# A change to a kernel

A Trainium2 kernel in raw Bass. Each change is traced through the code before it is run; then its result is given, and at the end why.

## The inputs

From the reference program:

~~~python
kernel_name = 'mk_xattn_seq_d4_seqx_r8_4c3444'
~~~

The reference program's inputs, by name, type and shape:

~~~text
x: float32 [8, 128, 256]
ctx_2048: float32 [8, 128, 256]
mask_BxS2_ik0: int32 [8, 128]
mask_BxS2_bf1: bool [8, 128]
mask_Bx1x2048_bf1: bool [8, 1, 256]
L0_xattn_Wqkv0: float32 [3072, 128]
L0_xattn_Wqkv1: float32 [3072, 128]
L0_xattn_Winj0: float32 [3072, 128]
L0_xattn_Winj1: float32 [3072, 128]
L0_xattn_Wo: float32 [128, 1024]
L0_xattn_bo: float32 [128]
L0_xattn_r_w_bias: float32 [16, 64]
L1_xattn_q_w: float32 [256, 256]
L1_xattn_q_b: float32 [256]
L1_xattn_kv_w: float32 [256, 512]
L1_xattn_kv_b: float32 [512]
L1_xattn_out_w: float32 [256, 256]
L1_xattn_out_b: float32 [256]
L1_xattn_postnorm_w: float32 [256]
L1_xattn_mlp_w1: float32 [256, 1024]
L1_xattn_mlp_b1: float32 [1024]
L1_xattn_mlp_w2: float32 [1024, 256]
L1_xattn_mlp_b2: float32 [256]
L2_xattn_ln1_w: float32 [256]
L2_xattn_ln1_b: float32 [256]
L2_xattn_q_w: float32 [256, 256]
L2_xattn_q_b: float32 [256]
L2_xattn_k_w: float32 [256, 256]
L2_xattn_k_b: float32 [256]
L2_xattn_v_w: float32 [256, 256]
L2_xattn_v_b: float32 [256]
L2_xattn_cproj_w: float32 [256, 256]
L2_xattn_cproj_b: float32 [256]
L2_xattn_ln2_w: float32 [256]
L2_xattn_ln2_b: float32 [256]
L2_xattn_fc_w: float32 [256, 1024]
L2_xattn_fc_b: float32 [1024]
L2_xattn_proj_w: float32 [1024, 256]
L2_xattn_proj_b: float32 [256]
L3_xattn_Wq: float32 [128, 128]
L3_xattn_bq: float32 [128]
L3_xattn_Wk: float32 [128, 128]
L3_xattn_bk: float32 [128]
L3_xattn_Wv: float32 [128, 128]
L3_xattn_bv: float32 [128]
~~~

## The kernel

This version passes the check below. Parts that the changes do not touch are left out, as marked.

~~~python
from contextlib import ExitStack
import concourse.bass as bass
from concourse import mybir
from concourse.alu_op_type import AluOpType as ALU
F32 = mybir.dt.float32
BF16 = mybir.dt.bfloat16
I32 = mybir.dt.int32
U8 = mybir.dt.uint8
ACT = mybir.ActivationFunctionType
AX_X = mybir.AxisListType.X
P = 128
B = 8
D = 256
# ... lines 14 to 34 left out
def alone(L):
    return [(L, k, [(L, g, "T") for g in ts], [(L, *pair)] if pair else []) for k, (ts, pair) in ALONE.items()]
# ... lines 37 to 46 stand in the diff
LAST3 = alone(3)
# ... lines 48 to 50 left out
def mix_of(b):
    return FIRST if b < 0 else LAST3 if b == B - 1 else BOTH
# ... lines 53 to 59 stand in the diff
    def mix(b, start, stop):
        for L, k, middle, end in mix_of(b)[start:stop]:
# ... lines 62 to 66 left out
    def banks0(b, names):
        pv.extend((b, *name) for name in names)
# ... lines 69 to 78 stand in the diff
            units(b, EARLY)
            mix(b, 0, 2)
            banks0(b + 1, [("pv", 0)])
        banks0(b, [(2, 0), (2, 1)])
# ... lines 83 to 92 stand in the diff
MX_SEQ, SC_SEQ, PV_SEQ = sequences()
PV_AT = {use: n for n, use in enumerate(PV_SEQ)}
MX_AT = {unit: n for n, unit in enumerate(MX_SEQ)}
SC_AT = {unit: n for n, unit in enumerate(SC_SEQ)}
SHIFTS = [unit[:3] for unit in MX_SEQ if unit[3] == "T"]
# ... lines 98 to 113 stand in the diff
         "yT2": ("oT", 3, 3), "n0": ("X", 4, 3), "n1": ("X", 4, 4), "v3": ("v3", 1, 1), "w4": ("x3", 1, 1),
         "q3": ("Q3", 3, 3), "u0": ("U3", 2, 1), "u1": ("U3", 2, 2)}
TAKEN.update({u: ({"q": "Q0", "k": "K0", "v": "V0"}[u[0]], 4, int(u[-1]) + 1) for u in PROJ})
def build(nc, z_in, ctxT_in, ctx_in, mask1, mask2, mask3, w0, wo, w1qk, w1v, w1o, w1a, w1b,
          w2qkv, w2o, w2a, w2b, w3, cols_in, rows_in, ident_in, hmask_in, sel_in, out):
    with ExitStack() as stack:
        def sb(name, shape, dt=F32):
            return stack.enter_context(nc.sbuf_tensor(name, shape, dt))
        def ps(name):
            return stack.enter_context(nc.psum_tensor(name, [P, 512], F32))
        def sem(name):
            return stack.enter_context(nc.semaphore(name))
# ... lines 126 to 130 left out
        GP = [ps(f"GP{i}") for i in range(2)]
        W0 = sb("W0", [P, 6, 4, 512])
        WO = sb("WO", [P, 8, P])
        W1QK = sb("W1QK", [P, 2, 2, D])
        W1V = sb("W1V", [P, 2, D])
# ... lines 136 to 143 left out
        ident = sb("ident", [P, P])
        identb = sb("identb", [P, P], BF16)
        hmask = sb("hmask", [P, 4 + 4 + 2 + 128])
        spread = hmask[:, 10:138].rearrange("p (i c) -> p i c", i=2)
# ... lines 148 to 150 left out
        stat0 = sb("stat0", [P, 20])
# ... lines 152 to 155 left out
        Q3 = work[:, 8 * D:12 * D].rearrange("p (t l) -> p t l", l=D)
        X, T, G = (work[:, 1024 * i:1024 * i + 1024] for i in range(3))
        zP = sb("zP", [P, D])
        uP = sb("uP", [P, D])
        zR = sb("zR", [P, D])
        uC = sb("uC", [P, D])
        hT = sb("hT", [P, 2, D])
        Q0 = sb("Q0", [P, 8, D])
        K0 = sb("K0", [P, 8, D])
        A0a = sb("A0a", [P, 2, D])
        K0b = sb("K0b", [P, 2, 2, D], BF16)
        Qb = sb("Qb", [P, 2, 2 * D], BF16)
        Q12b = sb("Q12b", [P, 8, P], BF16)
        Q3b = sb("Q3b", [P, 4, D], BF16)
        V0 = sb("V0", [P, 2, 1024])
# ... lines 171 to 175 left out
        nmT0 = sb("nmT0", [P, 2, D], BF16)
# ... lines 177 to 183 stand in the diff
        V1 = sb("V1", [P, 2, 17 * 32])
# ... lines 185 to 192 left out
        res1 = sb("res1", [P, D])
# ... lines 194 to 205 stand in the diff
        m1col = sb("m1col", [P, 1], I32)
# ... lines 207 to 223 left out
        def A0(m):
            return A0b[:, 2 * m - 2:2 * m, :] if m else A0a[:]
        def col(name, i=0):
            return cols[:, COLS[name][0] + i:COLS[name][0] + i + 1]
# ... lines 228 to 232 left out
        (ld_proj, ld_cols, ld_par, ld_rows, ld_wo, ld_w1, ld_w2, ld_w3, ld_mlp, ld_ctx, ld_res, ld_msk, ld_c3,
         st_u3, st_out) = (sem(n) for n in (
             "ld_proj", "ld_cols", "ld_par", "ld_rows", "ld_wo", "ld_w1", "ld_w2", "ld_w3", "ld_mlp", "ld_ctx",
             "ld_res", "ld_msk", "ld_c3", "st_u3", "st_out"))
        const_p, const_v = sem("const_p"), sem("const_v")
        mx_full = [sem(f"mx_full{i}") for i in range(2)]
        gp_full = [sem(f"gp_full{i}") for i in range(2)]
# ... lines 240 to 250 stand in the diff
            sem("s_" + n) for n in ("res1", "res2", "xa", "ssq", "var", "pow", "xb", "oT", "X", "sq", "T", "th",
# ... lines 252 to 259 stand in the diff
            return isinstance(b, int) and b == B - 1
        class Order:
            def __init__(self, names, base, b):
                self.names, self.base, self.b = names, base, b
            def at(self, name):
                n = self.names.index(name)
                return n % 2, self.base + n // 2
            def bank_taken(self, name):
                n = self.names.index(name) - 2
                if n < 0 and self.b is None:
                    return None
                if n < 0:
                    name, k = (PROJ[n], 0) if is_first(self.b) else (BODY[n], self.b - 1)
                else:
                    name = self.names[n]
                    k = (0 if self.b is None else self.b + 1) if name in PROJ else self.b
                tile, per_batch, count = TAKEN[name]
                return by_tile[tile], per_batch * k + count
        by_tile = {"x0": s_x0,  "qs": s_qs, "K1": s_K1, "V1": s_V1,
                   "xa": s_xa, "oT": s_oT, "X": s_X, "K2": s_K2, "x1": s_x1, "V2": s_V2, "K3": s_K3,
                   "v3": s_v3, "x3": s_x3, "Q3": s_Q3, "U3": s_U3, "Q0": s_Q0, "K0": s_K0, "V0": s_V0}
        def order_of(b):
            return Order(LAST if is_last(b) else BODY, b * GP_N + len(PROJ) // 2, b)
# ... lines 283 to 299 left out
        def pv_bank(*use):
            return PV[PV_AT[use] % 2]
        def pv_bank_taken(*use):
            n = PV_AT[use] - 2
            if n < 0:
                return s_U0, 0
            b, kind, *which = PV_SEQ[n]
# ... lines 307 to 313 stand in the diff
        def wait(eng, s, value):
            if isinstance(value, int) and value <= 0:
                return
            eng.wait_ge(s, value)
        class Apart:
            def __init__(self, eng, scratch, s, per_batch):
                self.eng, self.scratch, self.s, self.per_batch = eng, scratch, s, per_batch
            def begin(self, b):
                self.b, self.n = b, 0
            def wait(self, *waits):
                for s, v in waits:
                    wait(self.eng, s, v)
                wait(self.eng, self.s, self.b * self.per_batch + self.n)
                self.eng.tensor_tensor(self.scratch, half[:], half[:], ALU.add).then_inc(self.s, 1)
                self.n += 1
            def end(self):
                assert self.n == self.per_batch, self.n
        class Chain:
            def __init__(self, eng, s, per_batch):
                self.eng, self.s, self.per_batch = eng, s, per_batch
            def begin(self, b):
                self.b, self.n = b, 0
            def step(self, instruction, apart=None):
                instruction.then_inc(self.s, 1)
                self.n += 1
                if apart is not None:
                    apart.wait((self.s, self.b * self.per_batch + self.n))
                else:
                    self.eng.wait_ge(self.s, self.b * self.per_batch + self.n)
            def end(self):
                assert self.n == self.per_batch, self.n
# ... lines 345 to 352 left out
        def _(sp):
# ... lines 354 to 371 left out
            for dst, src in ((W2QKV, w2qkv), (W2O, w2o)):
                sp.dma_start(dst[:], src).then_inc(ld_w2, 16)
            sp.dma_start(W3[:], w3).then_inc(ld_w3, 16)
            def store_batch(b):
                sp.wait_ge(s_o3, b + 1)
                sp.dma_start(out[b], C3[:, 3, :]).then_inc(st_out, 16)
            def load_inputs(b):
# ... lines 379 to 385 stand in the diff
                sp.dma_start(m1col[:], mask1[b].rearrange("o p -> p o")).then_inc(ld_msk, 16)
                sp.dma_start(m2row[:], mask2[b].to_broadcast([P, P])).then_inc(ld_msk, 16)
                sp.dma_start(m2col[:], mask2[b].rearrange("o p -> p o")).then_inc(ld_msk, 16)
                sp.dma_start(m3row[:], mask3[b].to_broadcast([P, D])).then_inc(ld_msk, 16)
# ... lines 390 to 397 left out
            def body(b):
# ... lines 399 to 408 left out
                for half in range(2):
# ... lines 410 to 413 left out
                    for q in range(3):
                        for g in (2 * half, 2 * half + 1):
                            src = scratch.rearrange("(s r) g i -> g s r i", r=32)[g][:, 8 * q:8 * q + 8, :]
                            sp.dma_start(C3[32 * g:32 * g + 32, q, :], src).then_inc(ld_c3, 16)
# ... lines 418 to 420 left out
            store_batch(B - 1)
# ... lines 422 to 439 stand in the diff
                            mm = pe.matmul(dst, W0[:, piece, 2 * s + 1, at:at + P], uP[:, s * P:s * P + P],
                                           start=False, stop=True)
                else:
                    w, s = divmod(i, 2)
                    pe.wait_ge(ld_w0[4 + w], 16)
# ... lines 445 to 451 stand in the diff
                    if L == 0:
                        pe.wait_ge(s_Qb, 4 * b + g + 1)
                    elif L < 3:
                        pe.wait_ge(s_Qxb, 4 * b + 2 * (L - 1) + g + 1)
                    elif g == 0:
                        pe.wait_ge(s_Q3b, b + 1)
# ... lines 458 to 585 left out
            def spread_out(b, m):
# ... lines 587 to 611 stand in the diff
                    pe.wait_ge(*shifts(b, 3, g))
                    if g % 2 == 0:
                        pe.wait_ge(s_Q3, 3 * b + (3 if g else 1))
# ... lines 615 to 628 left out
            def pv3(b, k):
# ... lines 630 to 637 left out
                if g % 2 == 0 and kc == 0:
                    pe.wait_ge(*o.bank_taken(name))
                for s in range(HG):
                    j, e = divmod(s, 2)
                    mm = pe.matmul(bank[32 * s:32 * s + 32, g % 2 * D:g % 2 * D + D],
                                   V3[:, kc, HG * g + s, :], Pr[:, (n + j) % 4, e * D:e * D + D],
                                   start=(kc == 0), stop=(kc == 1), skip_group_check=True)
                    if e:
# ... lines 646 to 656 stand in the diff
                    if (L, k) == (3, 0):
                        for name in entry(b):
# ... lines 659 to 665 stand in the diff
                    for name in middle:
                        unit(*name)
                    if i:
                        before, at = mix[i - 1][:2]
                        if before == 0:
# ... lines 671 to 679 stand in the diff
            def mix_end(b):
# ... lines 681 to 701 stand in the diff
                def scores(c, kc):
                    n = SC_AT[b, L, 2 * (halves * c + kc)]
                    if kc == 0:
                        pe.wait_ge(*shifts(b, L, c))
                        pe.wait_ge(s_Qx, 4 * b + 2 * (L - 1) + c + 1)
                    for t in range(4):
                        for r in range(2):
                            half = slice(64 * r, 64 * r + 64)
                            if t == 0:
# ... lines 711 to 748 left out
            def maxima0(b):
# ... lines 750 to 759 stand in the diff
                    for s, v in ready:
                        pe.wait_ge(s, v)
                    return GP[bank], gp_full[bank]
                def transpose_pair(name, src, ready):
                    g, full = begin(name, ready)
# ... lines 765 to 774 left out
                def slots_out(name, W, which):
# ... lines 776 to 779 left out
                    mm.then_inc(full, 1)
                def mlp_in(name, *ready):
                    g, full = begin(name, *ready)
                    for j in range(4):
                        f = 4 * int(name[1]) + j
                        for c in range(2):
# ... lines 786 to 822 stand in the diff
                make03 = {3: maxima_pass(b, 3, None, b3row[:], [(s_K3b, b + 1)])}
                if more:
                    make03[0] = maxima0(b + 1)
                def after1(i):
                    if more and i >= 2:
                        make03[0](0, 2 * (i - 2))
                    if i == 1:
                        fill("qp1")
# ... lines 831 to 837 stand in the diff
                    make03[0](0, "T")
# ... lines 839 to 882 left out
                g, full = begin("v3")
# ... lines 884 to 886 left out
                mm.then_inc(full, 1)
                mlp_in("n0", (s_oT, 3 * b + 3), (ld_mlp, 64 * b + 64))
                mlp_in("n1")
                if more:
# ... lines 891 to 899 stand in the diff
                mix_end(b)
# ... lines 901 to 912 left out
        def _(act):
            def take(o, name):
                bank, n = o.at(name)
                act.wait_ge(gp_full[bank], n + 1)
                return GP[bank]
            def project(name, o):
                g = take(o, name)
                i = int(name[-1])
                if name[0] == "q":
                    for c in range(2):
                        ins = act.activation(Q0[:, 2 * i + c, :], g[:, c * D:c * D + D], ACT.Identity,
                                             bias=col("rwb", 2 * i + c))
                    ins.then_inc(s_Q0, 1)
                elif name[0] == "k":
                    act.activation(K0[:, 2 * i:2 * i + 2, :].rearrange("p c l -> p (c l)"), g[:], ACT.Copy)\
                        .then_inc(s_K0, 1)
                else:
                    w, s = divmod(i, 2)
                    act.activation(V0[:, s, w * 512:w * 512 + 512], g[:], ACT.Copy).then_inc(s_V0, 1)
# ... lines 932 to 954 left out
            def queries3(b, which):
                g = take(order_of(b), "q3")
                act.wait_ge(s_Q3b, b + 1)
                for dst, t in which:
                    ins = act.activation(dst[:, t, :], g[:, 0:D], ACT.Identity, scale=hmask[:, 4 + t:5 + t],
                                         bias=col("bqm", t))
                    if t % 2:
                        ins.then_inc(s_Q3, 1)
            def mixed(b, steps):
                mix = mix_of(b)
# ... lines 965 to 971 stand in the diff
                    for j in range(2):
# ... lines 973 to 975 left out
                            act.activation(Pr[:, (n + j) % 4, :], SC[j], ACT.Exp, scale=0.125).then_inc(p_ready, 1)
# ... lines 977 to 983 stand in the diff
                    if L == 0 and (k in (4, 6) or k == 2 and b < 0):
# ... lines 985 to 991 stand in the diff
                    evacuate(0, 3)
# ... lines 993 to 1019 left out
            def body(b):
                o = order_of(b)
                def fill(*names):
                    if not is_last(b):
                        for name in names:
                            project(name, o)
# ... lines 1026 to 1031 left out
                def keys(name, K, bias, width, s):
                    g = take(o, name)
                    for m in range(len(bias)):
                        ins = act.activation(K[:, m, :], g[:, m * width:m * width + width], ACT.Identity,
                                             bias=bias[m])
                    ins.then_inc(s, 1)
                def keys_bf16(K, Kb, s, sb):
                    act.wait_ge(s, b + 1)
# ... lines 1040 to 1046 stand in the diff
                    act.activation(lat, pv_bank(b, "lat")[:, 0:D], ACT.Copy).then_inc(s_lat, 1)
                def keys1():
                    g = take(o, "k1")
                    for dst, sem_done in ((K1b, s_K1b), (K1, s_K1)):
                        for m in range(2):
                            ins = act.activation(dst[:, m, :], g[:, m * D:m * D + D], ACT.Identity, bias=col("kb1", m))
                        ins.then_inc(sem_done, 1)
                keys1()
                latents()
# ... lines 1056 to 1061 stand in the diff
                attention12(b, 1, 1.0 / 16, after1)
                fill("vp0")
                act.wait_ge(s_xa, 2 * b + 1)
                act.activation(junk, xa[:], ACT.Square, accum_out=stat[:, 0:1]).then_inc(s_ssq, 1)
# ... lines 1066 to 1116 left out
            std3(B - 1)
# ... lines 1118 to 1124 stand in the diff
                return GP[bank]
            def project(name, o):
                g = take(o, name)
                i = int(name[-1])
                dve.tensor_tensor(Q0[:, 2 * i:2 * i + 2, :], g[:].rearrange("p (c l) -> p c l", c=2),
                                  colrange("rwb", 2 * i, 2 * i + 2).unsqueeze(2).to_broadcast([P, 2, D]), ALU.add)\
                    .then_inc(s_Q0, 1)
            def maxima(b, L, g, u):
# ... lines 1133 to 1143 left out
                for i in range(2):
# ... lines 1145 to 1152 left out
                    dve.tensor_reduce(dst, MX[(n + i) % 2][:].rearrange("p (a k) -> p a k", a=a), AX_X, ALU.max,
# ... lines 1154 to 1163 stand in the diff
                    if (L, k) == (3, 0):
                        for name in entry(b):
# ... lines 1166 to 1189 stand in the diff
                    dve.wait_ge(mx_full[(n + i) % 2], (n + i) // 2 + 1)
                dve.wait_ge(s_U0, 4 * b + m + 1)
                dve.tensor_tensor(A0(m), MXP[:, :, 0:D], A0(m), ALU.mult)\
                    .then_inc(s_A0, 1)
            def quotient(b, L, m):
                bank = pv_bank(b, L, m)
# ... lines 1196 to 1241 left out
            def end3(b):
                dve.wait_ge(s_nst, 3 * b + 3)
                dve.reciprocal(stat[:, 7:8], stat[:, 6:7]).then_inc(s_ninv, 1)
                dve.wait_ge(ld_c3, 16 * 3 * NG * (b + 1))
                dve.reciprocal(C3[:, 2, :], C3[:, 2, :]).then_inc(s_c3, 1)
            def body(b):
# ... lines 1248 to 1286 stand in the diff
                    maxima(b + 1, 0, 0, 2)
# ... lines 1288 to 1290 left out
                dve.tensor_tensor(xa[:], g[:, 0:D], res1[:], ALU.add).then_inc(s_xa, 1)
# ... lines 1292 to 1324 left out
                dve.tensor_tensor(V3[:, :, :, 0:8], g[:, 0:D].rearrange("p (c h d) -> p c h d", c=2, d=8),
                                  row("bv").rearrange("p (h d) -> p h d", d=8).unsqueeze(1)
                                  .to_broadcast([P, 2, NH, 8]), ALU.add).then_inc(s_v3, 1)
# ... lines 1328 to 1339 stand in the diff
                                            ALU.add, ALU.mult)
                ins.then_inc(s_Q3b, 1)
# ... lines 1342 to 1366 left out
        def _(pool):
# ... lines 1368 to 1393 left out
                        .then_inc(s_Qx, 1)
# ... lines 1395 to 1400 stand in the diff
                pool.wait_ge(s_ninv, b + 1)
# ... lines 1402 to 1420 left out
            def body(b):
# ... lines 1422 to 1424 left out
                apart.wait((ld_msk, 112 * b + 112))
                for dst, src, value in (
                        (b1row[:, 0:P], m1row[:], NEG), (b2row[:], m2row[:], NEG),
# ... lines 1428 to 1436 stand in the diff
                pool.tensor_tensor(res2[:], lat, row("b2"), ALU.add).then_inc(s_res2, 1)
# ... lines 1438 to 1452 left out
                pool.tensor_tensor(res2[:], xa[:], row("pb"), ALU.add).then_inc(s_res2, 1)
# ... lines 1454 to 1456 left out
                pool.wait_ge(s_msk, N_MSK * (b + 1))
# ... lines 1458 to 1463 stand in the diff
            pool.memset(half[:], -0.5)
# ... lines 1465 to 1467 left out
            for i in range(2):
                pool.memset(ones2[:, i, 16 * i:16 * i + 16], 1.0)
# ... lines 1470 to 1475 stand in the diff
            end3(B - 1)
            output3(B - 1)
def launch_constants(np):
    ident = np.eye(P, dtype=np.float32)
    p = np.arange(P)
    spread = [np.repeat(p[:, None] % 32 == i, 64, axis=1) for i in range(2)]
# ... lines 1482 to 1516 left out
    parts = {"bo": a["L0_xattn_bo"], "rwb": a["L0_xattn_r_w_bias"].reshape(-1), "qb1": l1["q_b"],
             "kb1": kv_b[:, 0], "b1": l1["mlp_b1"], "qb2": l2["q_b"], "kb2": l2["k_b"], "fcb": l2["fc_b"],
             "bqm": bqm.reshape(-1), "bq": bq, "bkm": bkm.reshape(-1), "pw": l1["postnorm_w"], "ln1w": l2["ln1_w"],
             "ln1b": l2["ln1_b"], "ln2w": l2["ln2_w"], "ln2b": l2["ln2_b"]}
# ... lines 1521 to 1523 left out
    ident, hmask, sel = launch_constants(np)
# ... lines 1525 to 1549 left out
~~~

## The check

Each version is built for the chip and then run in the instruction-level simulator with its race detector on. The run must end, and the outputs must be finite and agree with the reference within bounds. A version can fail by a data race, a semaphore race, a deadlock, NaN or inf, wrong values, a read of memory that it has not written, or a refusal by the build. The simulator fills memory that was never written with NaN and refuses most reads of bytes that still belong to an earlier tile.

## Change 1, to the kernel above

~~~diff
--- before.py
+++ after.py
@@ -37,10 +37,15 @@
 ENTRY = [(3, 0, 0), (3, 0, 2), (3, 0, "T")]
 EARLY = [(0, 0, 0), (0, 0, 2), (0, 0, "T"), (0, 1, 0)]
 BOTH = [(0, 0, [], []), (0, 1, [], []), (0, 2, [], []), (0, 3, [], []),
-        (0, 4, [(3, 0, 0)], [(3, 0, 2)]), (0, 5, [(3, 0, "T")], [(3, 1, 0)]), (3, 0, [], [(3, 1, 2)]),
-        (3, 1, [(3, 1, "T")], [(0, 3, 0)]), (3, 2, [], [(0, 3, 2)]), (3, 3, [(0, 3, "T")], [(3, 2, 0)]),
-        (0, 6, [], [(3, 2, 2)]), (0, 7, [(3, 2, "T")], [(3, 3, 0)]), (3, 4, [], [(3, 3, 2)]),
-        (3, 5, [(3, 3, "T")], [(0, 0, "B")]), (3, 6, [], [(0, 1, "B")]), (3, 7, [], [])]
+        (0, 4, [(0, 3, 2)], [("den", 1), (0, 3, "T"), ("recip", 0, 0), ("recip", 0, 1)]),
+        (0, 5, [(3, 0, 0)], []), (0, 6, [(3, 0, 2)], []), (0, 7, [("den", 2), (3, 0, "T")], [(3, 1, 0)]),
+        (3, 0, [], [("den", 3), (3, 1, 2)]),
+        (3, 1, [(3, 1, "T"), ("recip", 1, 0)], [(0, 0, "B")]),
+        (3, 2, [(0, 1, "B"), ("recip", 1, 1)], [("out", 0), (3, 2, 0)]),
+        (3, 3, [("out", 1), (3, 2, 2)], [("out", 2), ("out", 3), (3, 2, "T")]),
+        (3, 4, [(0, 2, "B")], [(3, 3, 0)]),
+        (3, 5, [(3, 3, 2), ("out", 4)], [("out", 5), (3, 3, "T")]),
+        (3, 6, [(0, 3, "B")], []), (3, 7, [("out", 6), ("out", 7)], [])]
 FIRST = alone(0)
 FIRST[6][3].append((0, 0, "B"))
 FIRST[7][3].append((0, 1, "B"))
@@ -53,7 +58,7 @@
 def sequences():
     mx, sc, pv = [], [], []
     def units(b, names):
-        for L, g, u in names:
+        for L, g, u in (name for name in names if name[0] in range(4)):
             b_of = b + 1 if L == 0 else b
             for v in ([u] if u == "T" else ["B0", "B1"] if u == "B" else [u, u + 1]):
                 mx.append((b_of, L, g, v))
@@ -69,10 +74,10 @@
     units(-1, EARLY)
     mix(-1, 0, 8)
     units(-1, [(0, 2, "B"), (0, 3, "B")])
-    banks0(0, [("pv", 0), ("pv", 1), ("den", 0), ("pv", 2), ("pv", 3), ("den", 1)])
+    banks0(0, [("pv", 0), ("pv", 1), ("den", 0), ("pv", 2), ("pv", 3), ("den", 1), ("wo",)])
     for b in range(B):
         more = b < B - 1
-        banks0(b, [("xT",), ("lat",), (1, 0), (1, 1)])
+        banks0(b, [("xT",), ("lat",), ("v1c",), (1, 0), (1, 1)])
         units(b, UNITS1)
         sc.extend((b, 1, n) for n in range(8))
         if more:
@@ -83,10 +88,9 @@
         units(b, UNITS2)
         sc.extend((b, 2, n) for n in range(4))
         if more:
-            units(b, [(0, 1, 2), (0, 1, "T"), (0, 2, 0), (0, 2, 2), (0, 2, "T")])
+            units(b, [(0, 1, 2), (0, 1, "T"), (0, 2, 0), (0, 2, 2), (0, 2, "T"), (0, 3, 0)])
             mix(b, 2, 16)
-            units(b, [(0, 2, "B"), (0, 3, "B")])
-            banks0(b + 1, [("pv", 1), ("den", 0), ("pv", 2), ("pv", 3), ("den", 1)])
+            banks0(b + 1, [("pv", 1), ("den", 0), ("pv", 2), ("pv", 3), ("den", 1), ("wo",)])
         else:
             mix(b, 0, 8)
     return mx, sc, pv
@@ -98,16 +102,16 @@
 def reduced(n):
     return sum(isinstance(unit[3], int) for unit in MX_SEQ[:n + 1])
 N_MSK = 7
-V_STEPS = 2 + 4 + 4
+V_STEPS = 4 + 4
 P_STEPS = 7
 F_STEPS = 6
 PROJ = [f"qp{i}" for i in range(4)] + [f"kp{i}" for i in range(4)] + [f"vp{i}" for i in range(4)]
-BODY = ["wo", "kp0", "kp1", "kp2", "q1", "k1", "v1", "v1c", "qp0", "qp1", "vp0", "o1", "vp1", "oT", "m0", "m1", "k2",
+BODY = ["kp0", "kp1", "q1", "k1", "v1", "qp0", "kp2", "qp1", "vp0", "o1", "vp1", "oT", "m0", "m1", "k2",
         "v2", "w2", "kp3", "yT", "qp2", "q2", "vp2", "vp3", "k3", "o2", "qp3", "yT2", "v3", "n0", "n1", "w4", "q3",
         "u0", "u1"]
 LAST = [u for u in BODY if u not in PROJ]
 GP_N = (len(BODY) - 2) // 2
-TAKEN = {"wo": ("x0", 1, 1), "q1": ("qs", 2, 1), "k1": ("K1", 1, 1), "v1": ("V1", 2, 1), "v1c": ("V1", 2, 2),
+TAKEN = {"q1": ("qs", 2, 1), "k1": ("K1", 1, 1), "v1": ("V1", 2, 1),
          "o1": ("xa", 2, 1), "oT": ("oT", 3, 1),
          "m0": ("X", 4, 1), "m1": ("X", 4, 2), "k2": ("K2", 1, 1), "w2": ("x1", 1, 1), "yT": ("oT", 3, 2),
          "q2": ("qs", 2, 2), "v2": ("V2", 1, 1), "o2": ("xa", 2, 2), "k3": ("K3", 1, 1),
@@ -177,7 +181,8 @@
         nm3 = sb("nm3", [P, 2, 2, P], BF16)
         nmT3 = sb("nmT3", [P, 2, D], BF16)
         U3 = sb("U3", [P, NG, D])
-        x0, lat, junk, rec = (U3[:, i, :] for i in range(4))
+        lat, junk, rec = (U3[:, i, :] for i in range(1, 4))
+        x0 = zR[:]
         qs = sb("qs", [P, D])
         K1 = sb("K1", [P, 2, D])
         K1b = sb("K1b", [P, 2, D], BF16)
@@ -194,12 +199,12 @@
         res2 = sb("res2", [P, D])
         xa = sb("xa", [P, D])
         xb = sb("xb", [P, D])
-        rec0 = xb[:]
+        rec0 = (xb[:], xa[:])
         oT = sb("oT", [P, 2, P])
         x1 = sb("x1", [P, D])
         x3 = x1
         stat = sb("stat", [P, 16])
-        gate = sb("gate", [P, 3])
+        gate = sb("gate", [P, 4])
         half = sb("half", [P, 1])
         warm = sb("warm", [P, 1])
         m1row = sb("m1row", [P, P], I32)
@@ -240,11 +245,11 @@
         sc_full, pv_done, den_done = sem("sc_full"), sem("pv_done"), sem("den_done")
         mx_done, nmT_ready, p_ready, ps_ready = (
             sem(n) for n in ("mx_done", "nmT_ready", "p_ready", "ps_ready"))
-        s_U0, s_R0, s_c3, s_Q3, s_Q3b = (sem("s_" + n) for n in ("U0", "R0", "c3", "Q3", "Q3b"))
-        (s_Q0, s_Qb, s_K0, s_V0, s_A0, s_x0, s_x0T, s_var0, s_pow0, s_latT, s_lat, s_hT, s_qs,
+        s_U0, s_R0, s_c3, s_Q3, s_Q3b, s_wo = (sem("s_" + n) for n in ("U0", "R0", "c3", "Q3", "Q3b", "wo"))
+        (s_Q0, s_Qb, s_K0, s_V0, s_A0, s_x0, s_x0T, s_var0, s_pow0, s_latT, s_lat, s_v1c, s_hT, s_qs,
          s_Qx, s_Qxb, s_K1, s_K1b, s_V1, s_K2,
          s_K2b, s_V2, s_K3, s_K3b, s_v3, s_V3, s_Ax, s_U3) = (sem("s_" + n) for n in (
-             "Q0", "Qb", "K0", "V0", "A0", "x0", "x0T", "var0", "pow0", "latT", "lat", "hT", "qs",
+             "Q0", "Qb", "K0", "V0", "A0", "x0", "x0T", "var0", "pow0", "latT", "lat", "v1c", "hT", "qs",
              "Qx", "Qxb", "K1", "K1b", "V1", "K2",
              "K2b", "V2", "K3", "K3b", "v3", "V3", "Ax", "U3"))
         (s_res1, s_res2, s_xa, s_ssq, s_var, s_pow, s_xb, s_oT, s_X, s_sq, s_T, s_th, s_G, s_x1, s_x3) = (
@@ -252,8 +257,8 @@
                                     "G", "x1", "x3"))
         (s_msk, s_xm, s_nst, s_ninv, s_xn, s_v, s_std, s_o3) = (
             sem("s_" + n) for n in ("msk", "xm", "nst", "ninv", "xn", "v", "std", "o3"))
-        v_step, p_step, f_step, v_apart, p_apart, n_apart = (
-            sem(n) for n in ("v_step", "p_step", "f_step", "v_apart", "p_apart", "n_apart"))
+        v_step, p_step, f_step, x_step, v_apart, p_apart, n_apart, x_apart = (
+            sem(n) for n in ("v_step", "p_step", "f_step", "x_step", "v_apart", "p_apart", "n_apart", "x_apart"))
         def is_first(b):
             return isinstance(b, int) and b == 0
         def is_last(b):
@@ -307,7 +312,11 @@
             if kind == "pv":
                 return s_U0, 4 * b + which[0] + 1
             if kind == "den":
-                return s_R0, 2 * b + which[0] + 1
+                return s_R0, 4 * b + 2 * which[0] + 2
+            if kind == "wo":
+                return s_x0, b + 1
+            if kind == "v1c":
+                return s_V1, 2 * b + 2
             if kind in ("xT", "lat"):
                 return (s_hT if kind == "xT" else s_lat), b + 1
             return s_Ax, 4 * b + 2 * (kind - 1) + which[0] + 1
@@ -379,7 +388,7 @@
                 wait(sp, s_V3, b)
                 sp.dma_start(hT[:, :, 0:P], ctxT_in[b]).then_inc(ld_ctx, 16)
                 sp.dma_start(uC[:], ctx_in[b]).then_inc(ld_ctx, 16)
-                wait(sp, s_x0, b)
+                wait(sp, s_x0T, b)
                 sp.dma_start(zR[:], z_in[b]).then_inc(ld_res, 16)
                 wait(sp, s_msk, N_MSK * b)
                 sp.dma_start(m1row[:], mask1[b].to_broadcast([P, P])).then_inc(ld_msk, 16)
@@ -422,18 +431,18 @@
             sp.wait_ge(st_out, 16 * B)
         @block.tensor
         def _(pe):
-            def project(name, o, k):
+            def project(name, o, k, parts=range(4)):
                 bank, n = o.at(name)
                 i = int(name[-1])
                 if name in ("qp0", "kp0"):
                     pe.wait_ge(ld_proj, 32 * k + 32)
-                if o.b is not None or n >= 1:
+                if 0 in parts and (o.b is not None or n >= 1):
                     pe.wait_ge(*o.bank_taken(name))
                 if name[0] in "qk":
                     for c in range(2):
                         piece, at = divmod((2 * i + c + (8 if name[0] == "k" else 0)) * P, 512)
                         pe.wait_ge(ld_w0[piece], 16)
-                        for s in range(2):
+                        for s in (s for s in range(2) if 2 * c + s in parts):
                             dst = GP[bank][:, c * D + s * P:c * D + s * P + P]
                             pe.matmul(dst, W0[:, piece, 2 * s, at:at + P], zP[:, s * P:s * P + P],
                                       start=True, stop=False)
@@ -445,7 +454,8 @@
                     pe.matmul(GP[bank][:], zP[:, s * P:s * P + P], W0[:, 4 + w, 2 * s, :], start=True, stop=False)
                     mm = pe.matmul(GP[bank][:], uP[:, s * P:s * P + P], W0[:, 4 + w, 2 * s + 1, :],
                                    start=False, stop=True)
-                mm.then_inc(gp_full[bank], 1)
+                if 3 in parts:
+                    mm.then_inc(gp_full[bank], 1)
             def maxima_pass(b, L, Kb, mrow, ready):
                 steps = STEPS[L]
                 def ready_group(g):
@@ -587,25 +597,30 @@
                 n = MX_AT[b, 0, m, "B0"]
                 for i in range(2):
                     wait(pe, *mx_bank_taken(n + i))
-                pe.wait_ge(s_R0, 2 * b + m // 2 + 1)
+                pe.wait_ge(s_R0, 4 * b + 2 * (m // 2) + 2)
                 for j in range(4):
                     i = j // 2
                     mm = pe.matmul(MX[i][64 * (j % 2):64 * (j % 2) + 64, 0:D],
-                                   spread[32 * j:32 * j + 32, m % 2, :], rec0[32 * j:32 * j + 32, :],
+                                   spread[32 * j:32 * j + 32, m % 2, :], rec0[m // 2][32 * j:32 * j + 32, :],
                                    start=True, stop=True, skip_group_check=True)
                     if j % 2:
                         mm.then_inc(mx_full[i], 1)
             def out_chunk(b, c):
-                o = order_of(b)
-                bank, n = o.at("wo")
+                bank = pv_bank(b, "wo")
                 if c == 0:
-                    pe.wait_ge(*o.bank_taken("wo"))
+                    pe.wait_ge(*pv_bank_taken(b, "wo"))
                     pe.wait_ge(ld_wo, 16)
                 pe.wait_ge(s_A0, 4 * b + c // 2 + 1)
-                mm = pe.matmul(GP[bank][:, 0:D], WO[:, c, :], A0(c // 2)[:, c % 2, :], start=(c == 0), stop=(c == 7),
+                mm = pe.matmul(bank[:, 0:D], WO[:, c, :], A0(c // 2)[:, c % 2, :], start=(c == 0), stop=(c == 7),
                                skip_group_check=True)
                 if c == 7:
-                    mm.then_inc(gp_full[bank], 1)
+                    mm.then_inc(s_wo, 1)
+            def transpose_x0(b):
+                wait(pe, *pv_bank_taken(b, "xT"))
+                pe.wait_ge(s_x0, b + 1)
+                for c in range(2):
+                    mm = pe.transpose(pv_bank(b, "xT")[:, c * P:c * P + P], x0[:, c * P:c * P + P], ident[:])
+                mm.then_inc(s_x0T, 1)
             def scores3(b, k):
                 g, kc = divmod(k, 2)
                 if kc == 0:
@@ -646,11 +661,14 @@
                         mm.then_inc(pv_done, 1)
             def mixed(b, steps, make):
                 mix = mix_of(b)
-                both = 0 <= b < B - 1
-                def unit(L, g, u):
-                    if u == "B":
+                def unit(L, g, u=None):
+                    if L == "den":
+                        denominators(b + 1, g)
+                    elif L == "out":
+                        out_chunk(b + 1, g)
+                    elif u == "B":
                         spread_out(b + 1, g)
-                    else:
+                    elif L != "recip":
                         make[L](g, u)
                 for i in steps:
                     L, k, middle, end = mix[i]
@@ -659,7 +677,7 @@
                             unit(*name)
                     if L == 0:
                         scores0(b + 1, k)
-                        if k in (3, 7):
+                        if b < 0 and k in (3, 7):
                             denominators(b + 1, k // 2 - 1)
                     else:
                         scores3(b, k)
@@ -671,9 +689,7 @@
                             pv0(b + 1, at)
                         else:
                             pv3(b, at)
-                        if both and (before, at) == (0, 7):
-                            denominators(b + 1, 3)
-                    if L == 0 and k == 4:
+                    if b < 0 and k == 4:
                         denominators(b + 1, 1)
                     for name in end:
                         unit(*name)
@@ -681,21 +697,25 @@
                 if b == B - 1:
                     pv3(b, 7)
                     return
+                more = b < B - 2
                 if b < 0:
                     pv0(0, 7)
                     denominators(0, 3)
-                for c in range(4):
-                    out_chunk(b + 1, c)
-                if b >= 0:
+                    for c in range(4):
+                        out_chunk(0, c)
+                    project("kp0", order_of(0), 1)
+                    for m in (2, 3):
+                        spread_out(0, m)
+                    for c in range(4, 8):
+                        out_chunk(0, c)
+                    transpose_x0(0)
+                else:
+                    if more:
+                        project("kp0", order_of(b + 1), b + 2, (0, 1))
+                    transpose_x0(b + 1)
                     pv3(b, 7)
-                elif B > 1:
-                    project("kp0", order_of(b + 1), b + 2)
-                for m in (2, 3):
-                    spread_out(b + 1, m)
-                for c in range(4, 8):
-                    out_chunk(b + 1, c)
-                if 0 <= b < B - 2:
-                    project("kp0", order_of(b + 1), b + 2)
+                    if more:
+                        project("kp0", order_of(b + 1), b + 2, (2, 3))
             def attention12(b, L, make, K, V, v_ready, amid=lambda g, u: None, before=lambda i: None,
                             after=lambda i: None):
                 halves = 2 if L == 1 else 1
@@ -750,10 +770,10 @@
                 return maxima_pass(b, 0, lambda h: K0b[:, h // HG % 2, h // 2 % 2, :], None, [])
             def body(b):
                 o = order_of(b)
-                def fill(*names):
+                def fill(*names, parts=range(4)):
                     if not is_last(b):
                         for name in names:
-                            project(name, o, b + 1)
+                            project(name, o, b + 1, parts)
                 def begin(name, *ready):
                     bank, n = o.at(name)
                     pe.wait_ge(*o.bank_taken(name))
@@ -786,37 +806,40 @@
                             mm = pe.matmul(g[:, j * P:j * P + P], WA[:, c, f * P:f * P + P], oT[:, c, :],
                                            start=(c == 0), stop=(c == 1), skip_group_check=True)
                     mm.then_inc(full, 1)
-                def mlp_out(name, which):
+                def mlp_out(name, which, between=None):
                     g, full = begin(name)
                     for f in range(8):
+                        if f == 4 and between:
+                            between()
                         if f % 4 == 0:
                             pe.wait_ge(s_G, 4 * b + 2 * which + f // 4 + 1)
                         mm = pe.matmul(g[:, 0:D], G[:, f * P:f * P + P], WB[:, f, :], start=(f == 0), stop=(f == 7))
                     mm.then_inc(full, 1)
-                wait(pe, *pv_bank_taken(b, "xT"))
-                pe.wait_ge(s_x0, b + 1)
-                for c in range(2):
-                    mm = pe.transpose(pv_bank(b, "xT")[:, c * P:c * P + P], x0[:, c * P:c * P + P], ident[:])
-                mm.then_inc(s_x0T, 1)
-                fill("kp1", "kp2")
+                fill("kp1")
                 heads_T("q1", W1QK[:, 0], lambda c: hT[:, c, P:D], P, (s_hT, b + 1), (ld_w1, 48))
                 heads_T("k1", W1QK[:, 1], lambda c: hT[:, c, :], D, (ld_ctx, 32 * b + 32))
-                def v1(name, kc):
-                    g, full = begin(name)
-                    for c in range(2):
-                        mm = pe.matmul(g[:, 0:D], hT[:, c, kc * P:kc * P + P], W1V[:, c, :],
-                                       start=(c == 0), stop=(c == 1))
-                    mm.then_inc(full, 1)
-                v1("v1", 1)
+                g, full = begin("v1")
+                for c in range(2):
+                    mm = pe.matmul(g[:, 0:D], hT[:, c, P:D], W1V[:, c, :], start=(c == 0), stop=(c == 1))
+                mm.then_inc(full, 1)
                 def amid1(g, u):
                     if (g, u) == (0, 0):
                         wait(pe, *pv_bank_taken(b, "lat"))
                         for c in range(2):
                             mm = pe.transpose(pv_bank(b, "lat")[:, c * P:c * P + P], hT[:, c, P:D], ident[:])
                         mm.then_inc(s_latT, 1)
-                        v1("v1c", 0)
+                        wait(pe, *pv_bank_taken(b, "v1c"))
+                        for c in range(2):
+                            mm = pe.matmul(pv_bank(b, "v1c")[:, 0:D], hT[:, c, 0:P], W1V[:, c, :],
+                                           start=(c == 0), stop=(c == 1))
+                        mm.then_inc(s_v1c, 1)
                     if (g, u) == (0, 2):
-                        fill("qp0")
+                        fill("qp0", parts=(0, 1, 2))
+                    if (g, u) == (0, "T"):
+                        fill("qp0", parts=(3,))
+                def before1(i):
+                    if i == 0:
+                        fill("kp2")
                 make = maxima_pass(b, 1, K1b, b1row[:],
                                    [(s_K1b, b + 1), (s_msk, N_MSK * b + N_MSK - 1)])
                 more = not is_last(b)
@@ -831,7 +854,7 @@
                 def slot(g, t):
                     return 32 * (g % 2 * 8 + g // 2 * 4 + t)
                 attention12(b, 1, make, K1, lambda g, t, kc: V1[:, kc, slot(g, t):slot(g, t) + 32],
-                            (s_V1, 2 * b + 2), amid1, after=after1)
+                            (s_V1, 2 * b + 2), amid1, before1, after1)
                 fill("vp0")
                 slots_out("o1", W1O, 0)
                 if more:
@@ -891,9 +914,9 @@
                     make03[0](2, 2)
                     scores0(b + 1, 3)
                     denominators(b + 1, 0)
-                mlp_out("w4", 1)
-                if more:
-                    make03[0](2, "T")
+                mlp_out("w4", 1, (lambda: make03[0](2, "T")) if more else None)
+                if more:
+                    make03[0](3, 0)
                 g, full = begin("q3", (s_x3, b + 1))
                 pe.matmul(g[:, 0:D], W3[:, 0, :], x3[:], start=True, stop=True).then_inc(full, 1)
                 mixed(b, range(4, 16) if more else range(8), make03)
@@ -965,7 +988,7 @@
                 for i in steps:
                     L, k, middle, end = mix[i]
                     n = SC_AT[b + (L == 0), L, 2 * k]
-                    if (L, k) == (0, 4) and b >= 0 or i == 0 and L == 3:
+                    if i == 0 and L == 3:
                         queries3(b, [(Q3, 0), (Q3, 1)])
                     if b < 0 and k == 0:
                         cast(0, 2)
@@ -977,7 +1000,10 @@
                         else:
                             act.activation(Pr[:, (n + j) % 4, :], SC[j], ACT.Exp, bias=bcol[:, 3 + k % 2:4 + k % 2],
                                            scale=8.0 ** -0.5).then_inc(p_ready, 1)
-                    if (L, k) == (0, 4) and b >= 0 or i == 0 and L == 3:
+                    if b >= 0 and L == 0 and k > 4:
+                        tile, t = ((Q3, 0), (Q3b, 2), (Q3, 2))[k - 5]
+                        queries3(b, [(tile, t), (tile, t + 1)])
+                    if i == 0 and L == 3:
                         queries3(b, [(Q3b, 2), (Q3b, 3), (Q3, 2), (Q3, 3)])
                     if b < 0 and k == 1:
                         cast(0, 3)
@@ -985,7 +1011,7 @@
                         evacuate(b + 1, k // 2 - 1)
                     if L == 3 and k == 4:
                         sums(b, 0)
-                    if L == 3 and k == 4 and b < B - 1:
+                    if L == 3 and k == 1 and b < B - 1:
                         evacuate(b + 1, 3)
             def mix_end(b):
                 if b < 0:
@@ -1040,7 +1066,7 @@
                     act.activation(Kb, K, ACT.Copy).then_inc(sb, 1)
                 if not is_first(b):
                     moments3(b - 1)
-                fill("kp0", "kp1", "kp2")
+                fill("kp0", "kp1")
                 def latents():
                     act.wait_ge(s_latT, b + 1)
                     wait(act, st_u3, 32 * b)
@@ -1056,6 +1082,8 @@
                 more = not is_last(b)
                 fill("qp0")
                 def after1(i):
+                    if i == 1:
+                        fill("kp2")
                     if more and i == 3:
                         fill("qp1")
                         cast(b + 1, 0)
@@ -1118,7 +1146,9 @@
         @block.vector
         def _(dve):
             chain = Chain(dve, v_step, V_STEPS)
-            apart = Apart(dve, gate[:, 1:2], v_apart, 7)
+            apart = Apart(dve, gate[:, 1:2], v_apart, 6)
+            chain0 = Chain(dve, x_step, 2)
+            apart0 = Apart(dve, gate[:, 3:4], x_apart, 1)
             def take(o, name):
                 bank, n = o.at(name)
                 dve.wait_ge(gp_full[bank], n + 1)
@@ -1154,10 +1184,12 @@
                                       negate=True).then_inc(mx_done, 1)
             def mixed(b, steps):
                 mix = mix_of(b)
-                def unit(L, g, u):
-                    if u == "B":
+                def unit(L, g, u=None):
+                    if L == "recip":
+                        reciprocals0(b + 1, g, u)
+                    elif u == "B":
                         quotient0(b + 1, g)
-                    else:
+                    elif L in (0, 3):
                         maxima(b + (L == 0), L, g, u)
                 for i in steps:
                     L, k, middle, end = mix[i]
@@ -1166,24 +1198,48 @@
                             unit(*name)
                     for name in middle:
                         unit(*name)
-                    if (L, k) == ((0, 5) if b < 0 else (3, 1)) and b < B - 1:
-                        reciprocals0(b + 1, 0)
+                    if b < 0 and k == 5:
+                        for i in range(2):
+                            reciprocals0(0, 0, i)
                     for name in end:
                         unit(*name)
             def mix_end(b):
+                if b < 0:
+                    for i in range(2):
+                        reciprocals0(0, 1, i)
+                    quotient0(0, 2)
+                    quotient0(0, 3)
                 if b < B - 1:
-                    reciprocals0(b + 1, 1)
-                    quotient0(b + 1, 2)
-                    quotient0(b + 1, 3)
+                    latent_norm(b + 1)
+            def latent_norm(b):
+                chain0.begin(b)
+                apart0.begin(b)
+                dve.wait_ge(ld_res, 16 * b + 16)
+                dve.wait_ge(s_wo, b + 1)
+                dve.scalar_tensor_tensor(out=x0, in0=pv_bank(b, "wo")[:, 0:D], scalar=col("bo"), in1=zR[:],
+                                         op0=ALU.add, op1=ALU.add).then_inc(s_x0, 1)
+                dve.wait_ge(s_x0T, b + 1)
+                g = pv_bank(b, "xT")
+                for c in range(2):
+                    ins = dve.bn_stats(stat0[:, 6 * c:6 * c + 6], g[:, c * P:c * P + P])
+                chain0.step(ins, apart0)
+                for c in range(2):
+                    ins = dve.bn_aggr(stat0[:, 12 + 2 * c:14 + 2 * c], stat0[:, 6 * c:6 * c + 6])
+                chain0.step(ins)
+                dve.tensor_scalar(stat0[:, 16:18], stat0[:, 13:16:2], 1e-5, None, ALU.add).then_inc(s_var0, 1)
+                dve.wait_ge(s_pow0, b + 1)
+                for c in range(2):
+                    ins = dve.tensor_scalar(hT[:, c, P:D], g[:, c * P:c * P + P], stat0[:, 12 + 2 * c:13 + 2 * c],
+                                            stat0[:, 18 + c:19 + c], ALU.subtract, ALU.mult)
+                ins.then_inc(s_hT, 1)
             def attention12(b, L, amid=lambda g, u: None):
                 for _, g, u in UNITS1 if L == 1 else UNITS2:
                     maxima(b, L, g, u)
                     amid(g, u)
-            def reciprocals0(b, half):
+            def reciprocals0(b, half, i):
                 dve.wait_ge(den_done, 4 * b + 2 * half + 2)
-                if half:
-                    dve.wait_ge(s_A0, 4 * b + 2)
-                dve.reciprocal(rec0, pv_bank(b, "den", half)[:, 0:D]).then_inc(s_R0, 1)
+                at = slice(P * i, P * i + P)
+                dve.reciprocal(rec0[half][:, at], pv_bank(b, "den", half)[:, at]).then_inc(s_R0, 1)
             def quotient0(b, m):
                 n = MX_AT[b, 0, m, "B0"]
                 for i in range(2):
@@ -1248,39 +1304,21 @@
                 o = order_of(b)
                 chain.begin(b)
                 apart.begin(b)
-                def v1(name, kc):
-                    g = take(o, name)
+                def v1(g, kc):
                     dve.tensor_tensor(values12(V1[:, kc, :]), g[:, 0:D].rearrange("p (j x d) -> p j x d", j=2, d=16),
                                       row("vb1").rearrange("p (j x d) -> p j x d", j=2, d=16), ALU.add)\
                         .then_inc(s_V1, 1)
-                dve.wait_ge(ld_res, 16 * b + 16)
-                wait(dve, st_u3, 32 * b)
-                g = take(o, "wo")
-                dve.scalar_tensor_tensor(out=x0, in0=g[:, 0:D], scalar=col("bo"), in1=zR[:], op0=ALU.add,
-                                         op1=ALU.add).then_inc(s_x0, 1)
-                dve.wait_ge(s_x0T, b + 1)
-                g = pv_bank(b, "xT")
-                for c in range(2):
-                    ins = dve.bn_stats(stat0[:, 6 * c:6 * c + 6], g[:, c * P:c * P + P])
-                chain.step(ins, apart)
-                for c in range(2):
-                    ins = dve.bn_aggr(stat0[:, 12 + 2 * c:14 + 2 * c], stat0[:, 6 * c:6 * c + 6])
-                chain.step(ins)
-                dve.tensor_scalar(stat0[:, 16:18], stat0[:, 13:16:2], 1e-5, None, ALU.add).then_inc(s_var0, 1)
-                dve.wait_ge(s_pow0, b + 1)
-                for c in range(2):
-                    ins = dve.tensor_scalar(hT[:, c, P:D], g[:, c * P:c * P + P], stat0[:, 12 + 2 * c:13 + 2 * c],
-                                            stat0[:, 18 + c:19 + c], ALU.subtract, ALU.mult)
-                ins.then_inc(s_hT, 1)
                 blocks12(b, o, 1)
-                v1("v1", 1)
+                v1(take(o, "v1"), 1)
                 more = not is_last(b)
                 def amid1(g, u):
                     if (g, u) == (0, 0):
-                        v1("v1c", 0)
+                        dve.wait_ge(s_v1c, b + 1)
+                        v1(pv_bank(b, "v1c"), 0)
                 attention12(b, 1, amid1)
                 if not is_first(b):
                     end3(b - 1)
+                wait(dve, st_u3, 32 * b)
                 quotient(b, 1, 0)
                 if more:
                     maxima(b + 1, 0, 0, 0)
@@ -1328,12 +1366,14 @@
                 mlp(b, o, ("n0", "n1"), "fcb", 1)
                 if more:
                     maxima(b + 1, 0, 2, 2)
+                if more:
+                    maxima(b + 1, 0, 2, "T")
                 g = take(o, "w4")
                 dve.wait_ge(s_res2, 2 * b + 2)
                 dve.scalar_tensor_tensor(out=x3[:], in0=g[:, 0:D], scalar=0.5, in1=res2[:], op0=ALU.mult,
                                          op1=ALU.add).then_inc(s_x3, 1)
                 if more:
-                    maxima(b + 1, 0, 2, "T")
+                    maxima(b + 1, 0, 3, 0)
                 g = take(o, "q3")
                 for t in range(2):
                     ins = dve.tensor_scalar(Q3b[:, t, :], g[:, 0:D], col("bq"), hmask[:, 4 + t:5 + t],
@@ -1395,6 +1435,10 @@
             def power(b, k):
                 pool.wait_ge(s_var, 3 * b + k)
                 pool.tensor_tensor(stat[:, 2:3], stat[:, 1:2], half[:], ALU.pow).then_inc(s_pow, 1)
+            def power0(b):
+                pool.wait_ge(s_var0, b + 1)
+                pool.tensor_tensor(stat0[:, 18:20], stat0[:, 16:18], half[:].to_broadcast([P, 2]), ALU.pow)\
+                    .then_inc(s_pow0, 1)
             def norm3(b):
                 norm.begin(b)
                 norm_apart.begin(b)
@@ -1428,9 +1472,6 @@
                         (b3row[:], m3row[:], NEG), (bcol[:, 0:1], m1col[:], NEG / 16),
                         (bcol[:, 2:3], m2col[:], NEG / 4), (bcol[:, 3:5], m3col[:], NEG * 8.0 ** -0.5)):
                     pool.tensor_scalar(dst, src, 0.0, value, ALU.is_equal, ALU.mult).then_inc(s_msk, 1)
-                pool.wait_ge(s_var0, b + 1)
-                pool.tensor_tensor(stat0[:, 18:20], stat0[:, 16:18], half[:].to_broadcast([P, 2]), ALU.pow)\
-                    .then_inc(s_pow0, 1)
                 blocks12(b, 1)
                 pool.wait_ge(s_lat, b + 1)
                 pool.tensor_tensor(res1[:], lat, row("ob1"), ALU.add).then_inc(s_res1, 1)
@@ -1458,6 +1499,7 @@
                 pool.tensor_tensor(xm[:], x3[:], m3[:], ALU.mult).then_inc(s_xm, 1)
                 if not is_last(b):
                     additions0(b + 1, [4, 5, 6])
+                    power0(b + 1)
                 apart.end()
             pool.memset(b1row[:], 0.0)
             pool.memset(bcol[:], 0.0)
@@ -1470,6 +1512,7 @@
                 pool.memset(sums2[:, i, i::2], 1.0).then_inc(const_p, 1)
             pool.wait_ge(const_p, 3)
             additions0(0, range(7))
+            power0(0)
             pool.wait_ge(ld_rows, 16)
             every_batch(body)
             norm3(B - 1)
~~~

### Trace

1. The hunks in order.
 - BOTH becomes (0,4..7) then (3,0..7), with "den", "recip" and "out" entries.
 - `units` filters names. PV_SEQ gains ("wo",) and ("v1c",); MX_SEQ gains (0,3,0) early.
 - BODY loses "wo" and "v1c", and "kp2" moves. V_STEPS goes 10 to 8.
 - x0 moves from U3[:,0] to zR; rec0 becomes (xb, xa); gate is [P,4].
 - Semaphores s_wo, s_v1c, x_step and x_apart are new; `pv_bank_taken` gains kinds; s_R0 is four per batch.
 - SP's zR load waits s_x0T.
 - PE: `project` takes parts, `out_chunk` uses a PV bank, `transpose_x0` moves to mix_end, and kp0, qp0 and w4 are split.
 - ACT: queries3 is spread over k = 5, 6, 7; evacuate 3 moves to (3,1); kp2 moves.
 - DVE: `latent_norm` moves to mix_end, reciprocals are halved, v1c is read from PV, and the st_u3 wait moves.
 - Pool: `power0` moves to the end of the previous batch.

2. GP counts. BODY falls from 36 to 34 names, so GP_N is 16. Names u0 and u1 at 32 and 33 increment pv_done, not gp_full, so 32 gp_full users give 16 per bank. kp0 sits at index 0, bank 0, and takes over from BODY[-2] = "u0" with s_U3 >= 2(b-1)+1; kp1 from u1. For b = 0 kp0 falls on PROJ[-2] = vp2. PE issues kp0, kp1, q1, k1, v1, qp0 (amid1), kp2 (before1(0)), qp1 (after1(1)), vp0, which is BODY's order. Counts agree.

3. Split projections. `parts=(0,1)` gives c=0, s=0,1; `(2,3)` gives c=1; `(0,1,2)` then `(3,)` likewise. Each 128-column part is a complete start/stop pair, so a later start clearing bank bits spoils no open sum (the Trainium skill's PSUM page says only bits are cleared). The increment needs 3 in parts, and the bank wait needs 0. Between kp0's halves, pv3(b,7) writes u1 in bank 1. Correct.

4. PV sequence for batch 0 onward: pv0 0, pv1 1, den0 2, pv2 3, pv3 4, den1 5, wo 6, xT 7, lat 8, v1c 9, (1,0) 10, (1,1) 11, pv0' 12, (2,0) 13, (2,1) 14, pv1' 15, den0' 16, pv2' 17, pv3' 18, den1' 19, wo' 20, xT' 21. Takers two back: wo waits pv3 (s_U0 4b+4); xT waits den1 (s_R0 4b+4); lat waits wo (s_x0 b+1); v1c waits xT (s_hT); (1,0) waits lat; (1,1) waits v1c (s_V1 2b+2, with v1 first and v1c second on DVE). Each is the last reader of its bank, so no two engines share a bank.

5. Does a loop form through wo? out 0 is at (3,2) end on PE and needs evacuate(b+1,3), which ACT does at (3,1) after exps of scores3(1). That needs pv0(b+1,7), issued at (3,0) because mix[i-1] is (0,7). No cycle. den 2 at (0,7) middle needs s_U0 for pv2, from ACT at k=6 after pv0(5), issued at (0,6). pv0(6) at (0,7) needs s_R0 4b+2, from DVE at (0,4) end after den 1. Closed.

6. s_R0: DVE increments (0,0), (0,1) at (0,4), then (1,0) at (3,1), (1,1) at (3,2). spread_out m=0,1 waits 4b+2; m=2 at (3,4) waits 4b+4. Out chunks 0 and 1 need s_A0 4b+1 from quotient0(0) at (3,1) end; 2 and 3 need quotient0(1) at (3,2) middle; 4 and 5 at (3,5) need quotient0(2) at (3,4); 6 and 7 at (3,7) need quotient0(3) at (3,6). PE issues each spread before the chunk that needs it.

7. Is xa free for rec0[1]? DVE's x3 waits s_res2 2b+2, after Pool reads xa; ACT's Square precedes s_ssq, the power and xb. The next xa write follows o1 on PE, after spread_out 3. xb's transposes precede w4, which DVE has taken. Both tiles are free.

8. The name filter: "den" and "out" never satisfy `in range(4)`, nor DVE's `L in (0, 3)`; PE drops "recip". One-argument names match `u=None`. MX order: (0,3,0) follows w4 on PE and x3 on DVE, as in `sequences`. PE's (2,"T") sits within w4, and DVE takes T before w4, so T's result never waits on w4.

9. L3 queries: ACT at k=5 writes Q3 0,1 (3b+1), k=6 Q3b 2,3 (3b+2), k=7 Q3 2,3 (3b+3). scores3(0) waits 3b+1 and g=2 waits 3b+3, both after (0,7). u1 is in q3's bank and waits 3b+3. Shifts (3,0,"T") at (0,7), (3,1,"T") at (3,1), (3,2,"T") at (3,3) and (3,3,"T") at (3,5) each precede their scores.

10. latent_norm. x0 in zR is an in-place write with identical patterns, after ld_res and s_wo. PE transposes it after s_x0; SP reloads only after s_x0T. hT[:, :, P:D] is overwritten after s_x0T b+1, behind every earlier PE reader. stat0[16:18] is rewritten after Pool's former read, ordered by s_pow0. Chain counts: body loses two steps (10 to 8) and one apart (7 to 6); chain0 has two and apart0 one, gate column 3 being its own scratch. The asserts hold.

11. The st_u3 wait left latent_norm with x0's move. rec in U3 is first written by quotient(b,1,0), after the new wait; lat keeps ACT's wait.

12. Pool's power0(b+1) waits s_var0 before body(b+1). DVE reaches it through s_wo and s_x0T, neither needing body(b+1) masks. power0(0) precedes ld_rows, and batch -1 is only layer 0. No loop.

13. Does SP load zR(b+1), and zP for kp0, before it waits on U3 of batch b, now behind transpose_x0(b+1)? The zR load needs s_V3 b+1, s_x0T b+1 and s_msk, all reached before the mix ends. The place of load_inputs in SP's body is left out, as are the pv_done formulas; nothing printed puts them too late.

14. The riskiest new access is x0 overwriting zR; `wait(sp, s_x0T, b)` and the s_x0 wait in transpose_x0 close it. The remaining exposure is a hang through the unprinted SP order. The forecast is that the version passes.

Verdict before the run: it passes the check (chance of passing: 77 in 100).

### Result

The version failed with a data race.

~~~text
RaceCondition: Single-core race (core 0)
READ(K1) without proper synchronization with prior op WRITE(K1) which is Activation instruction #821, but this READ is only synchronized with Activation instructions through #820.
Prior Instruction I-10226 : ACT Activation out=[dt.float32@K1_set:[[512, 128], [1, 256]]] in=[dt.float32@GP1_set:[[512, 128], [1, 256]], dt.float32@cols_set+11:[[50, 128], [1, 1]], 1, 0] func=ActivationFunctionType.Identity 
Current Instruction I-7617 :  PE Matmult out=[dt.float32@SC_set:[[1024, 128], [1, 512]]] in=[dt.float32@work_set:[[3072, 64], [1, 512]], dt.float32@K1_set:[[512, 64], [1, 128]]] start_tensor_calc=False stop_tensor_calc=True tile_size=(64, 128) tile_position=(0, 0)  update:S[sc_full]++1
~~~

## Trying a fix

PE's first layer-1 score matmul reads K1 while ordered only behind ACT #820; the K1 write is #821. In `keys1`, ACT writes K1b for both m, incrementing `s_K1b`, then K1, incrementing `s_K1`; the missing write is K1's m = 0 half. `make` waits for `s_K1b`, and `scores` for `s_Qx`. PE got `s_K1` through the bank of "v1c", two places after "k1" in the old BODY. Removing "v1c" from BODY passes that wait to "qp0", which `fill` skips in the last batch. In LAST it falls to "o1", after the scores. A repair must order both `K1` writes before the scores in every batch; a wait for `s_K1 >= b + 1` does so. `amid1` at (0, 0) is where the old wait stood. K2 keeps its cover: "w2" still takes k2's bank in both lists.

~~~diff
--- before.py
+++ after.py
@@ -829,4 +829,5 @@
                             mm = pe.transpose(pv_bank(b, "lat")[:, c * P:c * P + P], hT[:, c, P:D], ident[:])
                         mm.then_inc(s_latT, 1)
+                        pe.wait_ge(s_K1, b + 1)
                         wait(pe, *pv_bank_taken(b, "v1c"))
                         for c in range(2):
~~~

The wait covers both K1 halves, because `s_K1` is incremented by the second, and it stands before every layer-1 score. ACT reaches that increment from k1's bank before `latents`, so it needs nothing that PE issues after the new wait, and the old order had the same wait here. No count changes. The remaining risk is another last-batch wait lost with the shortened LAST, or wrong values that the race hid. Chance of passing: 86 in 100.

The patched version passed the check.

The run confirms that the added wait orders the reported `K1` read; the patched version was not run on a chip. The patch cures the fault and restores the old position of the wait. The v1c matmuls, which read no `K1`, now wait for it too. The head of `scores` is a narrower place. That `amid1` at (0, 0) precedes all layer-1 scores, and "w2" those of layer 2, rests in part on left-out lines.

## Why change 1 failed

The deciding rule comes from the code and the message: a wait on an engine's increment does not by itself cover what that engine issues after the incrementing instruction, so `s_K1b` says nothing of the later writes of `K1`, which `s_K1` announces. Before the change the bank hand-over at `begin("v1c")` protected the scores as a side effect, in BODY and LAST alike. By the Trainium skill's architecture page, engines order only through semaphores, so a chip has the same gap.

The trace in hindsight. Step 2 is true for BODY but stopped short. It counted BODY, said "PE issues kp0, kp1, q1, k1, v1, qp0 (amid1), kp2" and closed with "Counts agree." It never formed LAST, and it did not list the wait that the removed `begin("v1c")` carried. Moving v1c was checked in step 4 for its new bank alone. Printed lines were enough to raise the doubt: TAKEN maps "k1" to K1, `fill` tests `is_last(b)`, and the printed start of `scores` has no `s_K1`.

Step 14 called the remaining exposure "a hang", and step 13 pointed at SP's order; neither is what the run reported, and the patched version passed with SP's order untouched. Step 13 also errs in a detail: in `load_inputs` the wait on `s_msk` stands after the zR load, so that load does not need it. Step 11 named only `rec` and `lat` and left out `junk`, which also lies in U3. No step named a fault.

To carry over. When a change removes or moves a use of a rotating bank, list what else its hand-over wait was ordering, here a direct read of `K1`, and recompute the order for the last batch, where the filler uses drop out.
